# A change to a kernel

A Trainium2 kernel in Tile for eight cores. Each change is traced through the code before it is run; then its result is given, and at the end why.

## The inputs

From the reference program:

~~~python
kernel_name = 'mk_sandwich_d2_jaxref_r8_ad9cd8'
~~~

The reference program's inputs, by name, type and shape, before any split over the cores:

~~~text
L0_attn_x: bfloat16 [1, 2048, 128]
L0_attn_W_qkv: bfloat16 [128, 384]
L0_attn_b_qkv: bfloat16 [384]
L0_attn_W_proj: bfloat16 [128, 128]
L0_attn_b_proj: bfloat16 [128]
L0_ffn_wi: bfloat16 [512, 128]
L0_ffn_bi: bfloat16 [512]
L0_ffn_wo: bfloat16 [128, 512]
L0_ffn_bo: bfloat16 [128]
L0_ffn_lora_A: bfloat16 [8, 16, 128]
L0_ffn_lora_B: bfloat16 [8, 512, 16]
L0_ffn_gate_w: bfloat16 [8, 128]
L0_ffn_gate_b: bfloat16 [8]
L1_attn_Wq: bfloat16 [128, 1024]
L1_attn_Wkv: bfloat16 [128, 2048]
L1_attn_Wo: bfloat16 [1024, 128]
L1_attn_bo: bfloat16 [128]
L1_attn_pre_proj: bfloat16 [16, 16]
L1_attn_post_proj: bfloat16 [16, 16]
L1_attn_mem_k: bfloat16 [16, 16, 64]
L1_attn_mem_v: bfloat16 [16, 16, 64]
L1_ffn_ln_w: bfloat16 [128]
L1_ffn_ln_b: bfloat16 [128]
L1_ffn_router_w: bfloat16 [128, 8]
L1_ffn_gate_w: bfloat16 [8, 128, 256]
L1_ffn_up_w: bfloat16 [8, 128, 256]
L1_ffn_down_w: bfloat16 [8, 256, 128]
L1_ffn_sh_gate: bfloat16 [128, 256]
L1_ffn_sh_up: bfloat16 [128, 256]
L1_ffn_sh_down: bfloat16 [256, 128]
~~~

## The kernel

This version passes the check below. Parts that the changes do not touch are left out, as marked.

~~~python
import math
import ml_dtypes
import numpy as np
import concourse.bass as bass
from concourse import mybir
ALU = mybir.AluOpType
AF = mybir.ActivationFunctionType
AX = mybir.AxisListType
BF = mybir.dt.bfloat16
F16 = mybir.dt.float16
F32 = mybir.dt.float32
ALL = [list(range(8))]
STAGE = 9
FULL = 128
NEG = -59904.0
TOPK = 64
PROBES = 5
MAXDEV = 16.0
MAXSUM = 6e4
BIG = 1e30
MKB = 4
FOLD = {3: ((14, 13),), 1: ((9, 8), (7,))}
def on_act(it, r):
    return r > 1 and it in (15, 12) or r > 0 and it in (11, 10) or r == 1 and it in (9, 8)
def _norm_isf(p):
    lo, hi = -8.0, 8.0
    for _ in range(80):
        m = (lo + hi) / 2
        if 0.5 * math.erfc(m / math.sqrt(2)) > p:
            lo = m
        else:
            hi = m
    return (lo + hi) / 2
def _consts():
    bf = ml_dtypes.bfloat16
    ident = np.eye(128, dtype=np.float32)
# ... lines 37 to 55 left out
    iota8 = np.tile(np.arange(8, dtype=np.float32), (128, 1))
    zt = np.zeros((128, 32), np.float32)
    gt = np.zeros((128, 32), np.float32)
    for it in range(16):
# ... lines 60 to 66 left out
    iota_e = np.tile((np.arange(128) // 16).astype(np.float32), (128, 1))
    cf = np.concatenate([ident, bmask, bmask16, iota8, zt, gt, short, iota_e], 1).astype(np.float32)
    return ident.astype(bf), cb, cs, cf
def input_shard_spec():
    ax = ("core_a", "core_b", "hbm")
    return {
        "L0_attn_x": (None, ax, None),
        "L1_attn_pre_proj": (None, ax),
        "L1_attn_mem_v": (ax, None, None),
    }
def kernel(tc, ins, outs):
    nc = tc.nc
    v, s, g, te = nc.vector, nc.scalar, nc.gpsimd, nc.tensor
# ... lines 80 to 86 left out
    with ExitStack() as es:
# ... lines 88 to 91 left out
        eps = cst.tile([128, 2], F32, name="eps")
        g.memset(eps[:], 1e-5)
        epss = cst.tile([128, 2], F32, name="epss")
        g.memset(epss[:], 1e-10)
        ones_r = cst.tile([1, 128], BF, name="ones_r")
        g.memset(ones_r[:], 1.0)
        neg1 = cst.tile([128, 1], F32, name="neg1")
        g.memset(neg1[:], -1.0)
        ones256 = cst.tile([1, 256], BF, name="ones256")
        g.memset(ones256[:], 1.0)
        ones_c = cst.tile([128, 1], BF, name="ones_c")
        g.memset(ones_c[:], 1.0)
        s.preload_act_table_set("natural_log_exp_and_others")
        x_bf = act.tile([128, 2, 128], BF, name="x_bf")
        nc.sync.dma_start(out=x_bf[:], in_=ins["L0_attn_x"][0].rearrange("(p t) d -> p t d", t=2))
        ident = cst.tile([128, 128], BF, name="ident")
        nc.scalar.dma_start(out=ident[:], in_=ci_d[:, :])
        ident = ident[:]
        wqkv = wp.tile([128, 384], BF, name="wqkv")
        nc.sync.dma_start(out=wqkv[:], in_=ins["L0_attn_W_qkv"][:, :])
        qkvb = cst.tile([1, 384], BF, name="qkvb")
        nc.sync.dma_start(out=qkvb[:], in_=ins["L0_attn_b_qkv"].rearrange("(o f) -> o f", o=1))
        cb = cst.tile([128, cb_np.shape[1]], BF, name="cb")
        nc.sync.dma_start(out=cb[:], in_=cb_d[:, :])
        wq_n = wp.tile([128, 1024], BF, name="wq_n")
        nc.sync.dma_start(out=wq_n[:], in_=ins["L1_attn_Wq"][:, :])
        cf = cst.tile([128, cf_np.shape[1]], F32, name="cf")
        nc.sync.dma_start(out=cf[:], in_=cf_d[:, :])
        cs = cst.tile([16, cs_np.shape[1]], BF, name="cs")
        nc.sync.dma_start(out=cs[:], in_=cs_d[:, :])
        pre_n = wp.tile([16, 2], BF, name="pre_n")
        nc.sync.dma_start(out=pre_n[:], in_=ins["L1_attn_pre_proj"][:, :])
        wi_n = wp.tile([128, 4, 128], BF, name="wi_n")
        nc.sync.dma_start(out=wi_n[:], in_=ins["L0_ffn_wi"].rearrange("(c p) d -> p c d", p=128))
        wo_n = wp.tile([128, 512], BF, name="wo_n")
        nc.sync.dma_start(out=wo_n[:], in_=ins["L0_ffn_wo"][:, :])
        wk_n = wp.tile([128, 1024], BF, name="wk_n")
        nc.sync.dma_start(out=wk_n[:], in_=ins["L1_attn_Wkv"][:, 0:1024])
        la_n = wp.tile([128, 128], BF, name="la_n")
        nc.sync.dma_start(out=la_n[:], in_=ins["L0_ffn_lora_A"].rearrange("e r d -> (e r) d"))
        gw_n = wp.tile([8, 128], BF, name="gw_n")
        nc.sync.dma_start(out=gw_n[:], in_=ins["L0_ffn_gate_w"][:, :])
        lb_n = wp.tile([128, 4, 8, 16], BF, name="lb_n")
        for c in range(4):
            nc.gpsimd.dma_start(out=lb_n[:, c, :, :], in_=ins["L0_ffn_lora_B"][:, c * 128:(c + 1) * 128, :].rearrange("e p r -> p e r"))
        brow = cst.tile([7, 128], BF, name="brow")
# ... lines 138 to 141 left out
        rows = cst.tile([1, 128 * 2 + 8], BF, name="rows")
# ... lines 143 to 147 left out
        wv_n = wp.tile([128, 128], BF, name="wv_n")
# ... lines 149 to 153 left out
        mk_n = wp.tile([16, 16, 64], BF, name="mk_n")
        nc.sync.dma_start(out=mk_n[:], in_=ins["L1_attn_mem_k"].rearrange("h m d -> m h d"))
        mvx = wp.tile([32, 2, 65], BF, name="mvx")
        g.memset(mvx[:], 0.0)
        mv1 = wp.tile([16, 65], BF, name="mv1")
# ... lines 159 to 162 left out
        wo1 = wp.tile([128, 8, 128], BF, name="wo1")
        rw = wp.tile([128, 8], BF, name="rw")
        gw = wp.tile([128, 9, 256], BF, name="gw")
        uw = wp.tile([128, 9, 256], BF, name="uw")
        dw = wp.tile([128, 9, 2, 128], BF, name="dw")
        def late_weights(after):
            loads = [(wo1[:], ins["L1_attn_Wo"].rearrange("(c p) d -> p c d", p=128)),
                     (rw[:], ins["L1_ffn_router_w"][:, :]),
                     (gw[:, 0:8, :], ins["L1_ffn_gate_w"].rearrange("e h i -> h e i")),
                     (gw[:, 8, :], ins["L1_ffn_sh_gate"][:, :]),
                     (uw[:, 0:8, :], ins["L1_ffn_up_w"].rearrange("e h i -> h e i")),
                     (uw[:, 8, :], ins["L1_ffn_sh_up"][:, :])]
            for c in range(2):
                loads.append((dw[:, 0:8, c, :], ins["L1_ffn_down_w"][:, c * 128:(c + 1) * 128, :].rearrange("e p h -> p e h")))
                loads.append((dw[:, 8, c, :], ins["L1_ffn_sh_down"][c * 128:(c + 1) * 128, :]))
            for dst, src in loads:
                corner = dst[0:1, 0, 0:1] if len(dst.shape) == 3 else dst[0:1, 0:1]
                g.tensor_copy(corner, after)
                nc.sync.dma_start(out=dst, in_=src)
        PE_, ACT_, DVE_ = mybir.EngineType.PE, mybir.EngineType.Activation, mybir.EngineType.DVE
        def ln_stats(src, eps_=None):
            st = sm.tile([128, 2, 6], F32, name="lnst")
            mv = sm.tile([128, 2, 2], F32, name="lnmv")
            rs = sm.tile([128, 2], F32, name="lnrs")
# ... lines 187 to 196 left out
            cen = sm.tile([128, 2, 128], F32, name="cen")
# ... lines 198 to 200 left out
        def ln(dst, src, a=0):
            cen, rs = ln_stats(src)
            for t in range(2):
                v.tensor_scalar(dst[:, t, a:128], cen[:, t, a:128], rs[:, t:t + 1], None, op0=ALU.mult)
        def ln_add(dst, src, res, eps_=None):
            cen, rs = ln_stats(src, eps_)
            for t in range(2):
                v.scalar_tensor_tensor(dst[:, t, :], cen[:, t, :], rs[:, t:t + 1], res[:, t, :], op0=ALU.mult, op1=ALU.add)
        def allgather(dst, src):
            with tc.collective(replica_groups=ALL, shared_outs=[dst], sems=1) as cc:
                (recv,) = cc.sems
                inc = cc.remote_dma_broadcast_einops(dst, src, remote_sem=recv, repeat="R p f -> S p R f")
                cc.wait_inc(recv, inc, acquire=[dst])
        def dump(t3):
            act = es.enter_context(tc.sbuf_pool(name="dump", bufs=1))
            ob = t3
            if t3.dtype != BF:
                ob = act.tile([128, 2, 128], BF, name="dumpb")
                v.tensor_copy(ob[:], t3[:])
            oa = act.tile([128, 8, 256], BF, name="dumpa")
            allgather(oa[:], ob[:].rearrange("p t d -> p (t d)"))
            nc.sync.dma_start(
                out=out.rearrange("o (r p t) d -> p (o r) t d", r=8, t=2),
                in_=oa[:].rearrange("p r (t d) -> p r t d", t=2))
        bcol = cst.tile([128, 8], F32, name="bcol")
        x1 = act.tile([128, 2, 128], F32, name="x1")
        x2 = act.tile([128, 2, 128], F32, name="x2")
        x3 = act.tile([128, 2, 128], F32, name="x3")
        h3T = act.tile([128, 384], BF, name="h3T")
        xT = act.tile([128, 8, 384], BF, name="xT")
        Gk = act.tile([128, 2, 128], BF, name="Gk")
        Mk = act.tile([128, 32], BF, name="Mk")
        wvt = act.tile([128, 128], BF, name="wvt")
        with tc.psum_pool(name="ps1", bufs=1) as ps, tc.sbuf_pool(name="lt", bufs=1) as lt:
            def trans(src3, name, dst=None):
                p = ps.tile([128, 2, 128], BF, name="trp", bufs=1)
                for t in range(2):
                    te.transpose(p[:, t, :], src3[:, t, :], ident)
                if dst is None:
                    d = act.tile([128, 256], BF, name=name)
                    s.activation(d[:], p[:].rearrange("p t d -> p (t d)"), AF.Copy)
                    return d
                s.activation(dst.rearrange("f (p t) -> f t p", t=2), p[:], AF.Copy)
            def keep_warm(src, n, tag="pi"):
                p = ps.tile([128, 512], F32, name=tag, bufs=4 if tag == "pi" else 1)
                for _ in range(n):
                    te.matmul(p[:, 0:src.shape[-1]], lhsT=ident, rhs=src, start=True, stop=True, skip_group_check=True)
            with tc.manual_schedule(engines={PE_, ACT_, DVE_}):
                h1 = act.tile([128, 2, 128], BF, name="h1")
                ln(h1, x_bf)
                kp = ps.tile([128, 2, 128], F32, name="pb")
                vp = ps.tile([128, 2, 128], F32, name="pi", bufs=4)
                qp = ps.tile([128, 256], F32, name="pa")
                for t in range(2):
                    te.matmul(kp[:, t, :], lhsT=ones_r[:], rhs=qkvb[:, 128:256], start=(t == 0), stop=False, skip_group_check=True)
                    te.matmul(kp[:, t, :], lhsT=ones_r[:], rhs=ones_r[:], start=False, stop=False, skip_group_check=True)
                    te.matmul(vp[:, t, :], lhsT=ones_r[:], rhs=qkvb[:, 256:384], start=(t == 0), stop=False, skip_group_check=True)
                te.matmul(qp[:], lhsT=qkvb[:, 0:128], rhs=ones256[:], start=True, stop=False)
                te.matmul(qp[:], lhsT=ones_r[:], rhs=ones256[:], start=False, stop=False)
                h1T = trans(h1, "h1T")
                for t in range(2):
                    te.matmul(kp[:, t, :], lhsT=h1T[:, t * 128:(t + 1) * 128], rhs=wqkv[:, 128:256], start=False, stop=True, skip_group_check=True)
                for t in range(2):
                    te.matmul(vp[:, t, :], lhsT=h1T[:, t * 128:(t + 1) * 128], rhs=wqkv[:, 256:384], start=False, stop=True, skip_group_check=True)
                te.matmul(qp[:], lhsT=wqkv[:, 0:128], rhs=h1T[:], start=False, stop=True)
                ke = lt.tile([128, 2, 128], F32, name="ke")
                s.activation(ke[:], kp[:], AF.Exp, bias=neg1[:])
                vx = lt.tile([128, 2, 129], BF, name="vx")
                g.memset(vx[:, :, 128:129], 1.0)
                v.tensor_copy(vx[:, :, 0:128], vp[:])
                pk = lt.tile([128, 2, 128], BF, name="pk")
                v.scalar_tensor_tensor(pk[:], ke[:], 1.0, kp[:], op0=ALU.min, op1=ALU.max)
                qe = lt.tile([128, 256], F32, name="qe")
                s.activation(qe[:], qp[:], AF.Exp, bias=neg1[:])
                pq = lt.tile([128, 256], BF, name="pq")
                v.scalar_tensor_tensor(pq[:], qe[:], 1.0, qp[:], op0=ALU.min, op1=ALU.max)
                sWq = lt.tile([128, 2, 8, 128], BF, name="sWq")
                WkT = lt.tile([128, 8, 128], BF, name="WkT")
                sc = ps.tile([128, 8, 2], F32, name="trp")
                for c in range(8):
                    te.matmul(sc[:, c, :], lhsT=sel[0:16, c * 128:(c + 1) * 128], rhs=pre_n[:], start=True, stop=True)
                scs = wp.tile([128, 8, 2], F32, name="scs")
                v.tensor_scalar(scs[:], sc[:], 0.125, None, op0=ALU.mult)
                wiT = lt.tile([128, 4, 128], BF, name="wiT")
                lbT = lt.tile([128, 4, 128], BF, name="lbT")
                woT = lt.tile([128, 4, 128], BF, name="woT")
                gwT = wp.tile([128, 8], BF, name="gwT")
                laT = wp.tile([128, 128], BF, name="laT")
                def flip(dst, src):
                    p = ps.tile([128, 4, 128], BF, name="pi", bufs=4)
                    for c in range(4):
                        te.transpose(p[:, c, :], src(c), ident)
                    s.activation(dst[:], p[:], AF.Copy)
                def scaled_wq(hf):
                    p = ps.tile([128, 4, 128], F32, name="pi", bufs=4)
                    for c in range(4):
                        te.matmul(p[:, c, :], lhsT=wq_n[:, (hf * 4 + c) * 128:(hf * 4 + c + 1) * 128], rhs=dmat, start=True, stop=True)
                    return p
                def scale_wq(hf, p):
                    for k in range(2):
                        v.tensor_tensor(sWq[:, k, hf * 4:hf * 4 + 4, :], p[:], scs[:, hf * 4:hf * 4 + 4, k:k + 1].to_broadcast([128, 4, 128]), op=ALU.mult)
                def flip_wk(hf):
                    p = ps.tile([128, 4, 128], F32, name="pi", bufs=4)
                    for c in range(4):
                        te.matmul(p[:, c, :], lhsT=wk_n[:, (hf * 4 + c) * 128:(hf * 4 + c + 1) * 128], rhs=dmat, start=True, stop=True)
                    s.activation(WkT[:, hf * 4:hf * 4 + 4, :], p[:], AF.Copy)
                wq0 = scaled_wq(0)
                kv = ps.tile([128, 129], F32, name="misc")
                for t in range(2):
                    te.matmul(kv[:], lhsT=pk[:, t, :], rhs=vx[:, t, :], start=(t == 0), stop=(t == 1))
                kvm = lt.tile([128, 128], F32, name="kvm")
                kvc = act.tile([128, 9], F32, name="kvc")
                s.activation(kvc[:, 8:9], kv[:, 128:129], AF.Copy)
                v.tensor_tensor(kvm[:], kv[:, 0:128], bmask, op=ALU.mult)
                v.tensor_reduce(kvc[:, 0:8], kvm[:].rearrange("p (h m) -> p m h", m=8), axis=AX.X, op=ALU.add)
            kvg = lt.tile([128, 8, 9], F32, name="kvg")
            allgather(kvg[:], kvc[:])
            with tc.manual_schedule(engines={PE_, ACT_, DVE_}):
                scale_wq(0, wq0)
                flip(wiT, lambda c: wi_n[:, c, :])
                scale_wq(1, scaled_wq(1))
                flip(woT, lambda c: wo_n[:, c * 128:(c + 1) * 128])
                flip_wk(0)
                kvs = act.tile([128, 9], F32, name="kvs")
                v.tensor_reduce(kvs[:], kvg[:].rearrange("p r f -> p f r"), axis=AX.X, op=ALU.add)
                kvb = act.tile([128, 144], BF, name="kvb")
                v.tensor_tensor(kvb[:, 0:128].rearrange("p (h m) -> p h m", m=8), bmask.rearrange("p (h m) -> p h m", m=8),
                                kvs[:, 0:8].unsqueeze(1).to_broadcast([128, 16, 8]), op=ALU.mult)
                v.tensor_scalar(kvb[:, 128:144], bmask16, kvs[:, 8:9], None, op0=ALU.mult)
                ap_ = ps.tile([128, 2, 144], F32, name="pa")
                for t in range(2):
                    te.matmul(ap_[:, t, :], lhsT=pq[:, t * 128:(t + 1) * 128], rhs=kvb[:], start=True, stop=True)
                wtp = ps.tile([128, 136], BF, name="trp")
                te.transpose(wtp[:, 0:128], la_n[:], ident)
                te.transpose(wtp[:, 128:136], gw_n[:], ident[0:8, 0:8])
                flip(lbT, lambda c: lb_n[:, c, :, :].rearrange("p e r -> p (e r)"))
                flip_wk(1)
                bp = ps.tile([128, 8], BF, name="misc")
                te.transpose(bp[:, 0:7], brow[0:7, :], ident[0:7, 0:7])
                warm = sWq[:, 0, 0:4, :].rearrange("p c d -> p (c d)")
                keep_warm(warm, 12)
                den = act.tile([128, 2, 16], F32, name="den")
                v.tensor_scalar(den[:], ap_[:, :, 128:144], 1e-6, None, op0=ALU.add)
                v.reciprocal(den[:], den[:])
                at = lt.tile([128, 2, 128], F32, name="at")
                for t in range(2):
                    v.tensor_tensor(at[:, t, :].rearrange("p (h m) -> p h m", m=8), ap_[:, t, 0:128].rearrange("p (h m) -> p h m", m=8),
                                    den[:, t, :].unsqueeze(2).to_broadcast([128, 16, 8]), op=ALU.mult)
                v.tensor_copy(laT[:], wtp[:, 0:128])
                v.tensor_copy(gwT[:], wtp[:, 128:136])
                v.tensor_copy(bcol[:, 0:7], bp[:, 0:7])
                ln_add(x1, at, x_bf)
                h2 = act.tile([128, 2, 128], BF, name="h2")
                ln(h2, x1)
                h2T = trans(h2, "h2T")
                lg = ps.tile([128, 2, 8], F32, name="misc")
                for t in range(2):
                    te.matmul(lg[:, t, :], lhsT=ones_r[:], rhs=gb_r, start=(t == 0), stop=False, skip_group_check=True)
                    te.matmul(lg[:, t, :], lhsT=h2T[:, t * 128:(t + 1) * 128], rhs=gwT[:], start=False, stop=True, skip_group_check=True)
                hap = ps.tile([128, 2, 128], F32, name="pb")
                for t in range(2):
                    te.matmul(hap[:, t, :], lhsT=h2T[:, t * 128:(t + 1) * 128], rhs=laT[:], start=True, stop=True)
                ips = []
                for c in range(4):
                    ip = ps.tile([128, 2, 256], F32, name="pi", bufs=4)
                    ips.append(ip)
                    for j in range(2):
                        te.matmul(ip[:, j, :], lhsT=wiT[:, c, :], rhs=h2T[:], start=(j == 0), stop=False, skip_group_check=True)
                two_r = act.tile([1, 128], BF, name="two_r")
                g.memset(two_r[:], 2.0)
                fp = ps.tile([128, 2, 128], F32, name="pa")
                for t in range(2):
                    te.matmul(fp[:, t, :], lhsT=two_r[:], rhs=bo0_r, start=(t == 0), stop=False, skip_group_check=True)
                lgs = act.tile([128, 2, 8], F32, name="lgs")
                m8 = act.tile([128, 2, 8], F32, name="m8")
                i8 = act.tile([128, 2, 8], mybir.dt.uint32, name="i8")
                i8f = act.tile([128, 2, 8], F32, name="i8f")
                ex = act.tile([128, 2, 8], F32, name="ex")
                nm = act.tile([128, 2], F32, name="nm")
                vs = act.tile([128, 2], F32, name="vs")
                e2 = act.tile([128, 2], F32, name="e2")
# ... lines 382 to 391 left out
                hAm = lt.tile([128, 2, 2, 128], BF, name="hAm")
                for j in range(2):
                    for t in range(2):
                        v.scalar_tensor_tensor(hAm[:, t, j, :], iota_e, i8f[:, t, j:j + 1], hap[:, t, :], op0=ALU.is_equal, op1=ALU.mult)
                v.tensor_reduce(vs[:], ex[:], axis=AX.X, op=ALU.add)
                v.tensor_tensor(e2[:], ex[:, :, 0], ex[:, :, 1], op=ALU.add)
                v.reciprocal(e2[:], e2[:])
# ... lines 399 to 401 left out
                hAp = ps.tile([128, 2, 256], BF, name="trp")
                for j in range(2):
                    for t in range(2):
                        te.transpose(hAp[:, j, t * 128:(t + 1) * 128], hAm[:, t, j, :], ident)
                hAT = lt.tile([128, 2, 256], BF, name="hAT")
                s.activation(hAT[:, 0, :], hAp[:, 0, :], AF.Copy)
                v.tensor_copy(hAT[:, 1, :], hAp[:, 1, :])
                rl = lt.tile([128, 4, 2, 256], BF, name="rl")
                for c in range(4):
                    for j in range(2):
                        te.matmul(ips[c][:, j, :], lhsT=lbT[:, c, :], rhs=hAT[:, j, :], start=False, stop=True, skip_group_check=True)
                    if c % 2 == 0:
                        s.activation(rl[:, c, :, :], ips[c][:], AF.Relu, bias=bcol[:, 1 + c:2 + c])
                    else:
                        v.tensor_scalar(rl[:, c, :, :], ips[c][:], bcol[:, 1 + c:2 + c], 0.0, op0=ALU.add, op1=ALU.max)
                for c in range(4):
                    for t in range(2):
                        for j in range(2):
                            te.matmul(fp[:, t, :], lhsT=rl[:, c, j, t * 128:(t + 1) * 128], rhs=woT[:, c, :], start=False,
                                      stop=(c == 3 and j == 1), skip_group_check=True)
                keep_warm(warm, 14)
                ln_add(x2, fp, x1, vs)
                h3 = act.tile([128, 2, 128], BF, name="h3")
# ... lines 425 to 427 left out
                m2 = ps.tile([128, 128], F32, name="pb")
                for t in range(2):
                    te.matmul(m2[:], lhsT=h3[:, t, :], rhs=h3[:, t, :], start=(t == 0), stop=(t == 1))
                v.tensor_scalar(h3T[:, 256:384], m2[:], 1.0 / 256, None, op0=ALU.mult)
            allgather(xT[:], h3T[:])
            with tc.manual_schedule(engines={PE_, ACT_, DVE_}):
                mkp = ps.tile([128, 8, 16], BF, name="trp")
                for c in range(8):
                    te.transpose(mkp[:, c, :], mk_n[:, 2 * c:2 * c + 2, :].rearrange("m h d -> m (h d)"), ident[0:16, 0:16])
                mkT = wp.tile([128, 8, 16], BF, name="mkT")
                v.tensor_copy(mkT[:], mkp[:])
                gp = ps.tile([128, 2, 128], F32, name="pi", bufs=4)
                for k in range(2):
                    for c in range(8):
                        te.matmul(gp[:, k, :], lhsT=sWq[:, k, c, :], rhs=WkT[:, c, :], start=(c == 0), stop=(c == 7))
                s.activation(Gk[:], gp[:], AF.Copy)
                mp = ps.tile([128, 32], F32, name="misc")
                for k in range(2):
                    for c in range(8):
                        te.matmul(mp[:, k * 16:k * 16 + 16], lhsT=sWq[:, k, c, :], rhs=mkT[:, c, :], start=(c == 0), stop=(c == 7))
                v.tensor_copy(Mk[:], mp[:])
                wvp = ps.tile([128, 128], F32, name="trp")
                te.matmul(wvp[:], lhsT=dmat, rhs=wv_n[:], start=True, stop=True)
                v.tensor_copy(wvt[:], wvp[:])
                keep_warm(warm, 4)
        def xs(a, b):
            r = a // 256
            return xT[:, r, a - 256 * r:b - 256 * r]
        def xs2(a, b):
            return xT[:, a // 256:b // 256, 0:256]
        Qt = act.tile([128, 2, 2048], F16, name="Qt")
        Vx = act.tile([128, 16, 2, 65], BF, name="Vx")
        g.memset(Vx[:, :, :, 64:65], 1.0)
        g.memset(mvx[0:16, 0, 64:65], 1.0)
        onesm = act.tile([32, 1], BF, name="onesm")
        g.memset(onesm[:], 1.0)
        nc.sync.dma_start(out=mvx[16:32, 1, 64:65], in_=onesm[16:32, :])
        t0, sg, gs, mu, T = [{gi: act.tile([128, 8 if gi > 1 else 24], F32, name=f"{nm}{gi}") for gi in (3, 1)}
                             for nm in ("t0_", "sg", "gs", "mu", "T")]
        def part(d, gi):
            return d[3][:] if gi == 3 else d[1][:, 8 * gi:8 * gi + 8]
        M2 = act.tile([128, 128], F16, name="M2")
        pre = es.enter_context(tc.sbuf_pool(name="pre", bufs=2))
# ... lines 471 to 474 left out
        WT = [16 + 128 * (it + 1) for it in range(16)]
        S16 = {}
        for it in range(16):
            for h in range(2):
                S16[it, h] = sp.tile([128, WT[it]], F16, name=f"S{it}_{h}")
        oT = act.tile([128, 2048], BF, name="oT")
        with tc.psum_pool(name="ps3", bufs=1) as ps:
            def big(shape, dt=F32):
                return ps.tile(shape, dt, name="big", bufs=3)
            mp = big([128, 128])
            for r in range(8):
                te.matmul(mp[:], lhsT=ident, rhs=xT[:, r, 256:384], start=(r == 0), stop=(r == 7))
            v.tensor_scalar(M2[:], mp[:], 0.125, None, op0=ALU.mult)
            late_weights(M2[0:1, 0:1])
            def guess(b):
                c0, c1 = 512 * b, 512 * b + 512
                p = big([128, 2, 512])
                for h in range(2):
                    te.matmul(p[:, h, :], lhsT=Gk[:, h, :], rhs=xs2(c0, c1), start=True, stop=True)
                s.activation(Qt[:, :, c0:c1], p[:], AF.Copy)
                yield
                p = big([128, 2, 512])
                for h in range(2):
                    te.matmul(p[:, h, :], lhsT=M2[:], rhs=Qt[:, h, c0:c1], start=True, stop=True)
                prod = pre.tile([128, 2, 512], BF, name="prod")
                v.tensor_tensor(prod[:], p[:], Qt[:, :, c0:c1], op=ALU.mult)
                yield
                st = ps.tile([128, 2, 8], F32, name="acc0", bufs=1)
                for q in range(4):
                    for h in range(2):
                        u = 2 * q + h
                        te.matmul(st[:, 0, u:u + 1], lhsT=Qt[:, h, c0 + q * 128:c0 + (q + 1) * 128], rhs=M2[:, 0:1], start=True, stop=True)
                        te.matmul(st[:, 1, u:u + 1], lhsT=prod[:, h, q * 128:(q + 1) * 128], rhs=ones_c[:], start=True, stop=True)
                f = slice(8 * b, 8 * b + 8)
                mu_, sg_, t0_, gs_, T_ = [part(d, b) for d in (mu, sg, t0, gs, T)]
                v.tensor_copy(mu_, st[:, 0, :])
                v.tensor_tensor(sg_, mu_, mu_, op=ALU.mult)
                v.tensor_tensor(sg_, st[:, 1, :], sg_, op=ALU.subtract)
                v.tensor_scalar(sg_, sg_, 1e-20, None, op0=ALU.max)
                s.activation(sg_, sg_, AF.Ln)
                s.activation(sg_, sg_, AF.Exp, scale=0.5)
                v.tensor_tensor(t0_, sg_, zt[:, f], op=ALU.mult)
                v.tensor_tensor(T_, t0_, mu_, op=ALU.add)
                g.tensor_tensor(t0_, t0_, mu_, op=ALU.add)
                g.tensor_tensor(gs_, sg_, gt[:, f], op=ALU.mult)
                yield
            def values(q):
                p = big([128, 4, 2, 64])
                for t in range(4):
                    a = (q * 4 + t) * 128
                    te.matmul(p[:, t, :, :], lhsT=xs(a, a + 128), rhs=wvt[:], start=True, stop=True)
                s.activation(Vx[:, q * 4:q * 4 + 4, :, 0:64], p[:], AF.Copy)
            def scores(it, h):
                n = 128 * (it + 1)
                lq = Qt[:, h, it * 128:(it + 1) * 128]
                for c0 in range(0, n, 1024):
                    cw = min(1024, n - c0)
                    p = big([128, 1024])
                    for b0 in range(0, cw, 512):
                        bw = min(512, cw - b0)
                        last = c0 + b0 + bw == n
                        if last:
                            te.matmul(p[:, b0 + bw - 128:b0 + bw], lhsT=ident, rhs=negm, start=True, stop=False, skip_group_check=True)
                        k0 = c0 + b0
                        for k in range(k0, k0 + bw, 256) if bw % 256 else [None]:
                            if k is None:
                                te.matmul(p[:, b0:b0 + bw], lhsT=lq, rhs=xs2(k0, k0 + bw), start=not last, stop=True, skip_group_check=True)
                            else:
                                kw = min(256, k0 + bw - k)
                                te.matmul(p[:, b0 + k - k0:b0 + k - k0 + kw], lhsT=lq, rhs=xs(k, k + kw),
                                          start=not last, stop=True, skip_group_check=True)
                    ew = cw
                    if c0 + cw == n and cw < 1024:
                        te.matmul(p[:, cw:cw + 16], lhsT=xs(it * 128, it * 128 + 128), rhs=Mk[:, h * 16:h * 16 + 16],
                                  start=(cw % 512 == 0), stop=True, skip_group_check=True)
                        ew = cw + 16
                    s.activation(S16[it, h][:, c0:c0 + ew], p[:, 0:ew], AF.Copy)
                if n % 1024 == 0:
                    p = big([128, 16])
                    te.matmul(p[:], lhsT=xs(it * 128, it * 128 + 128), rhs=Mk[:, h * 16:h * 16 + 16], start=True, stop=True)
                    s.activation(S16[it, h][:, n:n + 16], p[:], AF.Copy)
            junk = act.tile([128, 2064], F16, name="junk")
            junka = act.tile([128, 2064], mybir.dt.int8, name="junka")
            T00 = act.tile([128, 2], F32, name="T00")
            def exact_rows(h):
                S = S16[0, h]
                mm = sm.tile([128, 8], F32, name="xm")
                w2 = sm.tile([128, 144], F16, name="xw")
# ... lines 563 to 568 left out
                mn = sm.tile([128, 144], F32, name="xmn")
                v.tensor_scalar(mn[:], S[:], -30000.0, 60000.0 * 2, op0=ALU.is_lt, op1=ALU.mult)
                v.tensor_tensor(mn[:], mn[:], S[:], op=ALU.add)
                lo = sm.tile([128, 1], F32, name="xlo")
                v.tensor_reduce(lo[:], mn[:], axis=AX.X, op=ALU.min)
                v.tensor_tensor(lo[:], lo[:], mm[:, 7:8], op=ALU.max)
                sl = sm.tile([128, 1], F32, name="xsl")
                v.tensor_scalar(sl[:], sg[1][:, h:h + 1], 0.002, None, op0=ALU.mult)
                v.tensor_tensor(T00[:, h:h + 1], lo[:], sl[:], op=ALU.subtract)
            good = act.tile([128, 64], F32, name="good")
            dev = act.tile([128, 32], F32, name="dev")
            def settle(r, b, cnt):
                if r == PROBES - 1:
                    f = slice(24, 32) if b == 3 else slice(0, 24)
                    g.tensor_scalar(dev[:, f], cnt, -float(TOPK), 1.0, op0=ALU.add, op1=ALU.mult)
                    g.tensor_tensor(dev[:, f], dev[:, f], dev[:, f], op=ALU.mult)
                    g.tensor_scalar(good[:, f], dev[:, f], MAXDEV * MAXDEV, 1.0, op0=ALU.is_le, op1=ALU.mult)
            nfold = [0]
            def search(b):
                lo_it, n = (12, 8) if b == 3 else (0, 24)
                its = [it for it in range(lo_it + n // 2 - 1, lo_it - 1, -1) if it > 0]
                cp = act.tile([128, 2, n], F32, name=f"cp{b}")
                L = act.tile([128, 2, n], F32, name=f"L{b}")
                tp = act.tile([128, 2, n], F32, name=f"tp{b}")
                m = act.tile([128, 2, n], F32, name=f"m{b}")
                d = act.tile([128, n], F32, name=f"d{b}")
                w = act.tile([128, n], F32, name=f"w{b}")
# ... lines 596 to 600 left out
                for r in range(PROBES):
                    for it in its:
                        if it == 7 and r < 2:
                            yield
                        if r > 1 and any(it in f for f in FOLD[b]):
                            continue
                        W = WT[it]
                        for h in range(2):
                            q = 2 * (it - lo_it) + h
                            if on_act(it, r):
                                s.activation(junka[:, 0:W], S16[it, h][:], AF.Sign, bias=T[b][:, q:q + 1], scale=-1.0, accum_out=cp[:, 0, q:q + 1])
                            else:
                                v.tensor_scalar(junk[:, 0:W], S16[it, h][:], T[b][:, q:q + 1], None, op0=ALU.is_ge, op1=ALU.add,
                                                accum_out=cp[:, 0, q:q + 1])
                    for f in FOLD[b] if r > 1 else ():
                        q0, nq = 2 * (f[-1] - lo_it), 2 * len(f)
                        nfold[0] += 1
                        fs = ps.tile([128, 4, 128], F32, name=f"acc{nfold[0] % 2}", bufs=1)
                        first = True
                        for it in f:
                            W = WT[it]
                            for h in range(2):
                                q = 2 * (it - lo_it) + h
                                mk = mkp.tile([128, 2064], BF, name="mk")
                                v.tensor_scalar(mk[:, 0:W], S16[it, h][:], T[b][:, q:q + 1], None, op0=ALU.is_ge)
                                for c in range(0, W, 128):
                                    cw = min(128, W - c)
                                    te.matmul(fs[:, q - q0, 0:cw], lhsT=ident, rhs=mk[:, c:c + cw], start=first, stop=(c + 128 >= W),
                                              skip_group_check=True)
                                    first = False
                        v.tensor_reduce(cp[:, 0, q0:q0 + nq], fs[:, 0:nq, :], axis=AX.X, op=ALU.add)
                    for it in its:
                        if on_act(it, r):
# ... lines 634 to 652 left out
                    u = sm.tile([128, 2, n], F32, name=f"u{b}")
# ... lines 654 to 678 left out
            def attend(gi):
                i0 = gi * 512
                tp = ps.tile([8, 128], F32, name="big", bufs=3)
                te.transpose(tp[:], part(T, gi), identf)
                tr = sm.tile([8, 128], F16, name="tr")
                s.activation(tr[:], tp[:], AF.Copy, scale=-1.0)
                for h in range(2):
                    nc.sync.dma_start(out=Qt[0:1, h, i0:i0 + 512], in_=tr[h::2, :])
                yield
                accs = {}
                def av(h, lhs, it, rhs, last):
                    new = h not in accs
                    if new:
                        accs[h] = ps.tile([128, 4, 65], F32, name=f"acc{h}", bufs=1)
                    te.matmul(accs[h][:, it - 4 * gi, :], lhsT=lhs, rhs=rhs, start=new, stop=last, skip_group_check=True)
                def post(p, np_, n, tag=""):
                    E = ep.tile([np_, 1024 if not tag else 512], F16, name="E" + tag, bufs=2 if tag else 3)
                    s.activation(E[0:np_, 0:n], p, AF.Exp)
                    if not tag:
                        nunit[0] += 1
                        if True:
                            M = ep.tile([128, 1024], F16, name="A")
                            v.tensor_scalar(M[:, 0:n], E[:, 0:n], 1.0, None, op0=ALU.is_ge)
                            B = ep.tile([128, 1024], F16, name="B")
                            v.tensor_tensor(B[:, 0:n], M[:, 0:n], E[:, 0:n], op=ALU.mult)
                            return (B,)
                    A = ep.tile([np_, 1024 if not tag else 512], F16, name="A" + tag, bufs=2 if tag else 3)
                    v.tensor_scalar(A[0:np_, 0:n], E[0:np_, 0:n], 1.0, None, op0=ALU.max)
                    B = ep.tile([np_, 1024 if not tag else 512], F16, name="B" + tag, bufs=2 if tag else 3)
                    v.tensor_scalar(B[0:np_, 0:n], E[0:np_, 0:n], 1.0, 1.0, op0=ALU.is_ge, op1=ALU.subtract)
                    return A, B
                p = ps.tile([128, 1024], F32, name="big", bufs=3)
                te.matmul(p[0:32, 0:512], lhsT=Mk[:], rhs=xs2(i0, i0 + 512), start=True, stop=False)
                for h in range(2):
                    te.matmul(p[0:32, 0:512], lhsT=msel[0:1, 32 * h:32 * h + 32], rhs=Qt[0:1, h, i0:i0 + 512], start=False, stop=(h == 1))
                AB = post(p[0:32, 0:512], 32, 512, "m")
                ob = ep.tile([128, 4, 128], BF, name="ob", bufs=2)
                yield
                for h in range(2):
                    for X in AB:
                        for it in range(4 * gi, 4 * gi + 4):
                            av(h, X[0:32, (it - 4 * gi) * 128:(it - 4 * gi + 1) * 128], it, mvx[:, h, :], False)
                    segs = [[(2 * a, 0, 512), (2 * a + 1, 512, 512)] for a in range(2 * gi)]
                    b = 4 * gi
                    segs.append([(b, 0, 512), (b + 1, 512, 384), (b + 3, 896, 128)])
                    segs.append([(b + 2, 0, 256)])
                    for unit in segs:
                        p = ps.tile([128, 1024], F32, name="big", bufs=3)
                        n = 0
                        for jb, o, w in unit:
                            diag = jb >= b
                            if diag:
                                te.matmul(p[:, o:o + 128], lhsT=ident, rhs=negT, start=True, stop=False, skip_group_check=True)
                            te.matmul(p[:, o:o + w], lhsT=xs(jb * 128, (jb + 1) * 128), rhs=Qt[:, h, i0 + 512 - w:i0 + 512],
                                      start=not diag, stop=True, skip_group_check=True)
                            n = max(n, o + w)
                        terms = post(p[:, 0:n], 128, n)
                        for jb, o, w in unit:
                            for X in terms:
                                for q in range(w // 128):
                                    it = 4 * gi + 4 - w // 128 + q
                                    last = X is terms[-1] and jb == max(it if it < b + 3 else b + 2, b if it == b else 0)
                                    av(h, X[:, o + q * 128:o + (q + 1) * 128], it, Vx[:, jb, h, :], last)
                        yield
                    rc = sm.tile([128, 4], F32, name="rc")
                    v.reciprocal(rc[:], accs[h][:, :, 64])
                    v.tensor_scalar(good[:, 32 + 8 * gi + 4 * h:36 + 8 * gi + 4 * h], rc[:], 1.0 / MAXSUM, None, op0=ALU.is_ge)
                    v.tensor_tensor(ob[:, :, h * 64:h * 64 + 64], accs[h][:, :, 0:64], rc[:].unsqueeze(2).to_broadcast([128, 4, 64]), op=ALU.mult)
                yield
                op_ = ps.tile([128, 4, 128], BF, name="big", bufs=3)
                for q in range(4):
                    te.transpose(op_[:, q, :], ob[:, q, :], ident)
                s.activation(oT[:, i0:i0 + 512], op_[:].rearrange("p q f -> p (q f)"), AF.Copy)
            def emit_scores(gi):
                for it in range(4 * gi + 3, 4 * gi - 1, -1):
                    for h in range(2):
                        scores(it, h)
            def step(gen, n=1):
                for _ in range(n):
                    next(gen, None)
            def drain(gen):
                for _ in gen:
                    pass
            s3, s1 = [search(b) for b in (3, 1)]
            def sc(*its):
                for it in its:
                    for h in range(2):
                        scores(it, h)
            g3, g2, g1, g0 = [guess(b) for b in (3, 2, 1, 0)]
            step(g3)
            scores(15, 0)
            step(g3, 2)
            scores(15, 1)
            for gen, it in ((g2, 14), (g1, 13), (g0, 12)):
                step(gen)
                scores(it, 0)
                step(gen)
                scores(it, 1)
                step(gen)
            step(s3)
            sc(11, 10, 9, 8)
            step(s1)
# ... lines 781 to 802 left out
            for k, a in enumerate(seq):
                nxt = seq[k + 1] if k < 3 else None
                step(a, left[k])
                if nxt is not None:
# ... lines 807 to 812 left out
            gm = act.tile([128, 1], BF, name="gm")
            v.tensor_reduce(gm[:], good[:], axis=AX.X, op=ALU.min)
            gp = ps.tile([1, 1], F32, name="big", bufs=3)
            gmm = te.matmul(gp[:], lhsT=gm[:], rhs=ones_c[:], start=True, stop=True)
            spin = ps.tile([128, 512], F32, name="big", bufs=3)
            with tc.issue_after(gmm.ins):
                for _ in range(7):
                    te.matmul(spin[:], lhsT=ident, rhs=Qt[:, 0, 0:512], start=True, stop=True, skip_group_check=True)
            gi32 = act.tile([1, 1], mybir.dt.int32, name="gi32")
            v.tensor_copy(gi32[:], gp[:])
            ngood = nc.values_load(gi32[0:1, 0:1], min_val=0, max_val=128)
            with tc.If(ngood < FULL):
                lo = act.tile([128, 32], F32, name="slo")
                hi = act.tile([128, 32], F32, name="shi")
                mid = act.tile([128, 32], F32, name="smid")
                cn = act.tile([128, 32], F32, name="scn")
                dl = act.tile([128, 32], F32, name="sdl")
                nmx = act.tile([128, 32], F32, name="snmx")
                tiles = [(it, h) for it in range(16) for h in range(2)]
                for u, (it, h) in enumerate(tiles):
                    v.tensor_reduce(nmx[:, u:u + 1], S16[it, h][:], axis=AX.X, op=ALU.max)
                v.memset(lo[:], -59000.0)
                v.tensor_scalar(hi[:], nmx[:], 1.0, None, op0=ALU.add)
                v.tensor_scalar(nmx[:], nmx[:], -1.0, None, op0=ALU.mult)
                with tc.For_i(0, 40, 1):
                    v.tensor_tensor(mid[:], lo[:], hi[:], op=ALU.add)
                    v.tensor_scalar(mid[:], mid[:], 0.5, None, op0=ALU.mult)
                    for u, (it, h) in enumerate(tiles):
                        v.tensor_scalar(junk[:, 0:WT[it]], S16[it, h][:], mid[:, u:u + 1], None, op0=ALU.is_ge, op1=ALU.add,
                                        accum_out=cn[:, u:u + 1])
                    v.tensor_scalar(cn[:], cn[:], TOPK - 0.5, None, op0=ALU.is_ge)
# ... lines 844 to 849 left out
                for it in range(16):
                    ob = ep.tile([128, 4, 128], BF, name="ob", bufs=2)
                    for h in range(2):
                        u, W, n = 2 * it + h, WT[it], 128 * (it + 1)
                        s.activation(junk[:, 0:W], S16[it, h][:], AF.Exp, bias=nmx[:, u:u + 1])
                        P = mkp.tile([128, 2064], BF, name="mk")
                        v.scalar_tensor_tensor(P[:, 0:W], S16[it, h][:], lo[:, u:u + 1], junk[:, 0:W], op0=ALU.is_ge, op1=ALU.mult)
                        acc = ps.tile([128, 65], F32, name=f"acc{h}", bufs=1)
                        for b0 in range(0, it + 1, 8):
                            nb = min(8, it + 1 - b0)
                            pt = ps.tile([128, 8, 128], BF, name="big", bufs=3)
                            for j in range(nb):
                                te.transpose(pt[:, j, :], P[:, (b0 + j) * 128:(b0 + j + 1) * 128], ident)
                            pts = ep.tile([128, 1024], F16, name="A")
                            s.activation(pts[:, 0:nb * 128], pt[:, 0:nb, :].rearrange("p j r -> p (j r)"), AF.Copy)
                            for j in range(nb):
                                te.matmul(acc[:], lhsT=pts[:, j * 128:(j + 1) * 128], rhs=Vx[:, b0 + j, h, :], start=(b0 + j == 0), stop=False)
                        pt = ps.tile([16, 128], BF, name="big", bufs=3)
                        te.transpose(pt[:], P[:, n:W], ident)
                        pts = ep.tile([16, 512], F16, name="Am", bufs=2)
                        s.activation(pts[:, 0:128], pt[:], AF.Copy)
                        te.matmul(acc[:], lhsT=pts[:, 0:128], rhs=mv1[:] if h else mvx[0:16, 0, :], start=False, stop=True)
                        rc = sm.tile([128, 4], F32, name="rc")
                        v.reciprocal(rc[:, 0:1], acc[:, 64:65])
                        v.tensor_scalar(ob[:, 0, h * 64:h * 64 + 64], acc[:, 0:64], rc[:, 0:1], None, op0=ALU.mult)
                    pt = ps.tile([128, 128], BF, name="big", bufs=3)
# ... lines 876 to 879 left out
        oG = act.tile([128, 8, 256], BF, name="oG")
        with tc.psum_pool(name="ps4", bufs=1) as ps:
            def trans(src3, name):
                p = ps.tile([128, 2, 128], BF, name="misc", bufs=1)
                for t in range(2):
                    te.transpose(p[:, t, :], src3[:, t, :], ident)
                return p
            spin = ps.tile([128, 512], F32, name="spin", bufs=1)
            def keep_warm(src, n):
                for _ in range(n):
                    te.matmul(spin[:, 0:src.shape[-1]], lhsT=ident, rhs=src, start=True, stop=True, skip_group_check=True)
# ... lines 891 to 894 left out
            with tc.manual_schedule(engines={PE_, ACT_, DVE_}):
                yp = ps.tile([128, 2, 128], F32, name="pa")
# ... lines 897 to 905 left out
                h4 = act.tile([128, 2, 128], F32, name="h4")
                h5 = act.tile([128, 2, 128], BF, name="h5")
                st = sm.tile([128, 2, 6], F32, name="lnst")
                mv = sm.tile([128, 2, 2], F32, name="lnmv")
                r2 = sm.tile([128, 2, 2], F32, name="lnr2")
# ... lines 911 to 918 left out
                cen = act.tile([128, 2, 128], F32, name="cen")
# ... lines 920 to 924 left out
                xf = act.tile([128, 256], BF, name="xf")
                v.tensor_scalar(xf[:], xp[:].rearrange("p t d -> p (t d)"), bcol[:, 5:6], bcol[:, 6:7], op0=ALU.mult, op1=ALU.add)
                lg = ps.tile([128, 2, 8], F32, name="misc")
                for t in range(2):
                    te.matmul(lg[:, t, :], lhsT=xf[:, t * 128:(t + 1) * 128], rhs=rw[:], start=True, stop=True)
                hm = act.tile([128, 9, 2, 256], BF, name="hm")
                sl = act.tile([128, 2, 2, 256], BF, name="sl")
                gpp = ps.tile([128, 2, 256], F32, name="pg")
                for c in range(2):
                    te.matmul(gpp[:, c, :], lhsT=gw[:, 8, c * 128:(c + 1) * 128], rhs=xf[:], start=True, stop=True)
                up8 = ps.tile([128, 2, 256], F32, name="pu", bufs=2)
# ... lines 936 to 938 left out
                m8 = act.tile([128, 2, 8], F32, name="m8b")
                i8 = act.tile([128, 2, 8], mybir.dt.uint32, name="i8b")
                i8f = act.tile([128, 2, 8], F32, name="i8fb")
                wm = act.tile([128, 2, 8], BF, name="wm")
                ts_ = act.tile([128, 2], F32, name="tsc")
                lgs = act.tile([128, 2, 8], F32, name="lgs2")
# ... lines 945 to 955 left out
                wmp = ps.tile([8, 256], BF, name="misc")
# ... lines 957 to 959 left out
                wmT = act.tile([8, 256], BF, name="wmT")
                v.tensor_copy(wmT[:], wmp[:])
                bm = act.tile([128, 8, 256], BF, name="bm")
                xe = act.tile([128, 8, 256], BF, name="xe")
                on = act.tile([128, 8, 256], BF, name="on")
                def spread(e2_):
                    bp2 = ps.tile([128, 2, 256], F32, name="pb", bufs=2)
                    two = slice(2 * e2_, 2 * e2_ + 2)
                    for q in range(2):
                        e = 2 * e2_ + q
                        te.matmul(bp2[:, q, :], lhsT=esel[0:8, e * 128:(e + 1) * 128], rhs=wmT[:], start=True, stop=True)
                    s.activation(bm[:, two, :], bp2[:], AF.Copy)
                    v.tensor_tensor(xe[:, two, :], bm[:, two, :], xf[:].unsqueeze(1).to_broadcast([128, 2, 256]), op=ALU.mult)
                fp = ps.tile([128, 2, 128], F32, name="pa")
                def down(e, first, last):
                    for t in range(2):
                        for c in range(2):
                            te.matmul(fp[:, t, :], lhsT=hm[:, e, c, t * 128:(t + 1) * 128], rhs=dw[:, e, c, :], start=(first and t == 0 and c == 0),
                                      stop=(last and c == 1), skip_group_check=True)
                gpp = ps.tile([128, 2, 256], F32, name="pg")
                upp = ps.tile([128, 2, 256], F32, name="pu", bufs=2)
                def project(dst, w, e):
                    for c in range(2):
                        te.matmul(dst[:, c, :], lhsT=w[:, e, c * 128:(c + 1) * 128], rhs=xe[:, e, :], start=(e == 0 and c == 0),
                                  stop=(e == 7), skip_group_check=True)
# ... lines 985 to 1001 left out
                hr = act.tile([128, 2, 256], BF, name="hr")
# ... lines 1003 to 1010 left out
                r4 = act.tile([128, 2, 128], F32, name="r4")
                v.tensor_tensor(r4[:], fp[:], h4[:], op=ALU.add)
                x4 = act.tile([128, 2, 128], BF, name="x4")
# ... lines 1014 to 1016 left out
~~~

## The check

Each version is built for the chip and then run in the instruction-level simulator with its race detector on. The run must end, and the outputs must be finite and agree with the reference within bounds. A version can fail by a data race, a semaphore race, a deadlock, NaN or inf, wrong values, a read of memory that it has not written, or a refusal by the build. The simulator fills memory that was never written with NaN and refuses most reads of bytes that still belong to an earlier tile. Tile gives a tile its slot at its first write; tiles of one tag take their slots in the order in which the code first writes them, while other ready work may be reordered; a deadlock over slots is found when the kernel is built. The race detector takes semaphore waits and drains, with what follows from them, as order. Queue order serves between TensorE's matmuls and transposes, except in the row-tile case below; on another engine it does not order a compute instruction's write after an earlier compute instruction's read, whatever the distance. It also counts as data races, when nothing orders them, two engines on one PSUM bank and 32-partition quadrant, reads included; two matmuls from different row tiles of one tiling mode into one bank and quadrant; and two Pool instructions in which different Q7 cores both read or both write the same 16 partitions, the cores being counted from each operand's start partition. A wait on an engine's compute instruction covers its earlier compute instructions. Most reads of SBUF or PSUM bytes last written under another tensor's name are refused, padding included.

## Change 1, to the kernel above

~~~diff
--- before.py
+++ after.py
@@ -296,9 +296,9 @@
                     for c in range(4):
                         te.matmul(p[:, c, :], lhsT=wq_n[:, (hf * 4 + c) * 128:(hf * 4 + c + 1) * 128], rhs=dmat, start=True, stop=True)
                     return p
-                def scale_wq(hf, p):
+                def scale_wq(eng, hf, p):
                     for k in range(2):
-                        v.tensor_tensor(sWq[:, k, hf * 4:hf * 4 + 4, :], p[:], scs[:, hf * 4:hf * 4 + 4, k:k + 1].to_broadcast([128, 4, 128]), op=ALU.mult)
+                        eng.tensor_tensor(sWq[:, k, hf * 4:hf * 4 + 4, :], p[:], scs[:, hf * 4:hf * 4 + 4, k:k + 1].to_broadcast([128, 4, 128]), op=ALU.mult)
                 def flip_wk(hf):
                     p = ps.tile([128, 4, 128], F32, name="pi", bufs=4)
                     for c in range(4):
@@ -312,13 +312,14 @@
                 kvc = act.tile([128, 9], F32, name="kvc")
                 s.activation(kvc[:, 8:9], kv[:, 128:129], AF.Copy)
                 v.tensor_tensor(kvm[:], kv[:, 0:128], bmask, op=ALU.mult)
-                v.tensor_reduce(kvc[:, 0:8], kvm[:].rearrange("p (h m) -> p m h", m=8), axis=AX.X, op=ALU.add)
+                kvr = v.tensor_reduce(kvc[:, 0:8], kvm[:].rearrange("p (h m) -> p m h", m=8), axis=AX.X, op=ALU.add)
             kvg = lt.tile([128, 8, 9], F32, name="kvg")
             allgather(kvg[:], kvc[:])
             with tc.manual_schedule(engines={PE_, ACT_, DVE_}):
-                scale_wq(0, wq0)
+                with tc.issue_after(kvr.ins):
+                    scale_wq(v, 0, wq0)
                 flip(wiT, lambda c: wi_n[:, c, :])
-                scale_wq(1, scaled_wq(1))
+                scale_wq(g, 1, scaled_wq(1))
                 flip(woT, lambda c: wo_n[:, c * 128:(c + 1) * 128])
                 flip_wk(0)
                 kvs = act.tile([128, 9], F32, name="kvs")
@@ -481,11 +482,12 @@
         with tc.psum_pool(name="ps3", bufs=1) as ps:
             def big(shape, dt=F32):
                 return ps.tile(shape, dt, name="big", bufs=3)
-            mp = big([128, 128])
-            for r in range(8):
-                te.matmul(mp[:], lhsT=ident, rhs=xT[:, r, 256:384], start=(r == 0), stop=(r == 7))
-            v.tensor_scalar(M2[:], mp[:], 0.125, None, op0=ALU.mult)
-            late_weights(M2[0:1, 0:1])
+            def second_moment():
+                mp = big([128, 128])
+                for r in range(8):
+                    te.matmul(mp[:], lhsT=ident, rhs=xT[:, r, 256:384], start=(r == 0), stop=(r == 7))
+                v.tensor_scalar(M2[:], mp[:], 0.125, None, op0=ALU.mult)
+                late_weights(M2[0:1, 0:1])
             def guess(b):
                 c0, c1 = 512 * b, 512 * b + 512
                 p = big([128, 2, 512])
@@ -524,7 +526,7 @@
                     a = (q * 4 + t) * 128
                     te.matmul(p[:, t, :, :], lhsT=xs(a, a + 128), rhs=wvt[:], start=True, stop=True)
                 s.activation(Vx[:, q * 4:q * 4 + 4, :, 0:64], p[:], AF.Copy)
-            def scores(it, h):
+            def scores(it, h, share=False):
                 n = 128 * (it + 1)
                 lq = Qt[:, h, it * 128:(it + 1) * 128]
                 for c0 in range(0, n, 1024):
@@ -548,7 +550,10 @@
                         te.matmul(p[:, cw:cw + 16], lhsT=xs(it * 128, it * 128 + 128), rhs=Mk[:, h * 16:h * 16 + 16],
                                   start=(cw % 512 == 0), stop=True, skip_group_check=True)
                         ew = cw + 16
-                    s.activation(S16[it, h][:, c0:c0 + ew], p[:, 0:ew], AF.Copy)
+                    if share and c0:
+                        v.tensor_copy(S16[it, h][:, c0:c0 + ew], p[:, 0:ew])
+                    else:
+                        s.activation(S16[it, h][:, c0:c0 + ew], p[:, 0:ew], AF.Copy)
                 if n % 1024 == 0:
                     p = big([128, 16])
                     te.matmul(p[:], lhsT=xs(it * 128, it * 128 + 128), rhs=Mk[:, h * 16:h * 16 + 16], start=True, stop=True)
@@ -766,12 +771,13 @@
                         scores(it, h)
             g3, g2, g1, g0 = [guess(b) for b in (3, 2, 1, 0)]
             step(g3)
-            scores(15, 0)
+            second_moment()
+            scores(15, 0, True)
             step(g3, 2)
-            scores(15, 1)
+            scores(15, 1, True)
             for gen, it in ((g2, 14), (g1, 13), (g0, 12)):
                 step(gen)
-                scores(it, 0)
+                scores(it, 0, it == 14)
                 step(gen)
                 scores(it, 1)
                 step(gen)
~~~

### Trace

1. The diff, hunk by hunk.
 - `scale_wq(eng, hf, p)`: the engine becomes a parameter. It touches `sWq` and `scs` in SBUF, and the tile `p` of tag `pi` (4 slots, pool `ps1`).
 - `kvr = v.tensor_reduce(...)`: keeps the instruction that writes `kvc[:, 0:8]`.
 - `with tc.issue_after(kvr.ins): scale_wq(v, 0, wq0)`: ordering for the two Vector multiplies of half 0.
 - `scale_wq(g, 1, scaled_wq(1))`: half 1 goes to GpSimd.
 - `second_moment()`: wraps the `mp`, `M2` and `late_weights` lines. It touches tag `big` (3 slots), `M2`, and the corners of the late weights.
 - `scores(..., share=False)`: with `share and c0`, the copy of the second chunk into `S16` moves from ScalarE to VectorE.
 - Driver: `second_moment()` comes after the first `step(g3)`; `share` is true for it = 15 (both h) and for (14, 0).

2. `scale_wq(v, 0, wq0)`. With hf = 0 it issues two multiplies, k = 0 and k = 1, reading `p[:]` = `wq0` of shape [128, 4, 128] F32: 4 × 128 × 4 = 2048 bytes, one bank. The other input is `scs[:, 0:4, k:k + 1]` broadcast to [128, 4, 128], and the output is `sWq[:, k, 0:4, :]` in bf16. Only one tensor input is in PSUM, because `scs` comes from `wp.tile`, an SBUF tile written earlier by `v.tensor_scalar(scs[:], sc[:], 0.125, ...)`. Is the engine legal here? Vector reads PSUM and SBUF and writes SBUF, so half 0 is the old instruction unchanged.

3. `issue_after(kvr.ins)`. The block traces only instructions on Vector, which is the engine of `kvr`. The edge runs from an earlier instruction to later ones: the reduce precedes the multiplies in the code already. Could it close a cycle? The reduce depends on `kvm`, which depends on `kv` (tag `misc`), which depends on `pk` and `vx`. None of these reads `sWq` or needs the slot of `wq0` released. In code order `pi` has been taken by `vp` and `wq0`, two of four slots. No cycle arises. The use of `.ins` on a returned object has its counterpart in `gmm.ins`.

4. `scale_wq(g, 1, scaled_wq(1))`. First the argument: `scaled_wq(1)` allocates `p = ps.tile([128, 4, 128], F32, name="pi", bufs=4)`. The pool is `tc.psum_pool(name="ps1", bufs=1) as ps`, so the tile lies in PSUM. Four matmuls write `p[:, c, :]` for c = 0 to 3, from `wq_n[:, 512:640]` up to `wq_n[:, 896:1024]`, and the tile is returned. Inside `scale_wq`, `eng` is `g`, and `v, s, g, te = nc.vector, nc.scalar, nc.gpsimd, nc.tensor` makes `g` the GpSimd engine. For k = 0 the instruction is `g.tensor_tensor(sWq[:, 0, 4:8, :], p[:], scs[:, 4:8, 0:1].to_broadcast([128, 4, 128]), op=ALU.mult)`; for k = 1 the same with `sWq[:, 1, 4:8, :]` and `scs[:, 4:8, 1:2]`.

5. Is operand `p[:]` legal for GpSimd? The Trainium skill, in "PSUM — Partial Sum Buffer", says that GpSimd can neither read nor write PSUM, and that any GpSimd operation with a PSUM operand fails the back end's verifier. Is there any route by which the operand is not in PSUM? `scaled_wq` returns the tile itself, with no copy to SBUF between, and the matmul that writes it can only have PSUM as its output. Could the instruction be rerouted to another engine? It is issued on `nc.gpsimd` explicitly, and automatic choice of engine belongs to `nc.any` alone. The question stays open in no direction: both trips, k = 0 and k = 1, carry an illegal operand, on every schedule.

6. Do the printed GpSimd operations of the kernel keep to SBUF? `g.tensor_tensor(t0_, t0_, mu_, op=ALU.add)` and `g.tensor_tensor(gs_, sg_, gt[:, f], op=ALU.mult)` take `act` and constant tiles; `g.tensor_copy(corner, after)` takes `M2`, an `act` tile. The new multiply is the first printed GpSimd operation with a `ps` tile.

7. The remaining places. `second_moment()` is called after `step(g3)`. The first stage of `guess(3)` reads `Gk` and `xs2(1536, 2048)` and writes `Qt[:, :, 1536:2048]`; it does not read `M2`. The first reader of `M2` in `guess(3)` is its second stage, `lhsT=M2[:]`, reached by `step(g3, 2)` after `second_moment()` has been traced. So `M2` is written before it is read. `scores(15, 0, True)` lies between and reads `Qt`, `xT` and `Mk` only. `late_weights` still runs after the write of `M2`, and its GpSimd copy reads `M2[0:1, 0:1]` from SBUF.

8. Slots of `big`. The new order of first writes is: the `Qt` product of block 3 (4096 bytes, two banks), `mp`, then the two chunks of (15, 0). Each tile is released by its own evacuation (`s.activation` into `Qt`, `v.tensor_scalar` into `M2`, the copies into `S16`), and none of these waits for a later `big` tile. Three slots of two banks plus `acc0` and `acc1` make 8 banks, as before. No deadlock follows.

9. `share` in `scores`. For it = 15, n = 2048 and c0 takes 0 and 1024. At c0 = 0 the condition `share and c0` is false, so ScalarE copies columns 0:1024. At c0 = 1024, cw = 1024 and ew = 1024; the condition `cw < 1024` is false, so Vector copies `S16[15, h][:, 1024:2048]`. Columns 2048:2064 follow from the separate `p` because 2048 % 1024 = 0. For it = 14, n = 1920: the second chunk has cw = 896 and ew = 912, which Vector writes to 1024:1936, and WT[14] = 16 + 1920 = 1936. All columns are covered.

10. Vector reads the F32 `p` in PSUM and writes F16 in SBUF; the rule on narrow writes concerns PSUM outputs, so this is legal. The two copies of one `S16` tile come from different `big` slots and write disjoint columns. Tile orders each copy after its matmuls and before the reuse of its slot. This place closes.

11. Weighing. The `second_moment` move, the `issue_after` block and the shared copies close on the printed lines. The GpSimd multiply of half 1 reads a PSUM tile in both of its trips. That does not depend on timing and is met when the kernel is built, before any simulation of values or races. The forecast is a refusal by the build at `scale_wq(g, 1, scaled_wq(1))`.

Verdict before the run: the build refuses it (chance of passing: 2 in 100).

### Result

The version was refused by the build.

~~~text
ValueError: I-296 (InstTensorTensor): ins[0], tensor 'pi_291', is in PSUM, which the Pool engine (nc.gpsimd) cannot read or write, and the compiler refuses it. Issue this instruction on nc.vector or nc.scalar, or give it a tensor in SBUF
~~~

## Trying a fix

Steps 4 and 5 of the trace found this fault. The message's ins[0], tensor 'pi_291', is the tag `pi` tile that `scaled_wq(1)` returns, and the Pool engine is the `g` passed in `scale_wq(g, 1, scaled_wq(1))`. A repair has to issue both multiplies on an engine that reads PSUM.

~~~diff
--- before.py
+++ after.py
@@ -320,5 +320,5 @@
                     scale_wq(v, 0, wq0)
                 flip(wiT, lambda c: wi_n[:, c, :])
-                scale_wq(g, 1, scaled_wq(1))
+                scale_wq(v, 1, scaled_wq(1))
                 flip(woT, lambda c: wo_n[:, c * 128:(c + 1) * 128])
                 flip_wk(0)
~~~

With `v` both halves multiply on VectorE, which reads the `pi` tile in PSUM and writes `sWq` in SBUF, as the passing kernel did. The `issue_after` block, `second_moment()` and the shared copies stay. They rest on the trace's slot count for `big` and on orderings that Tile adds; the build stopped before they were tested, so a second fault could show there, most likely around the edge from `kvr` or the left-out lines. That risk is small. Chance of passing: 88 in 100.

The patched version passed the check.

The run confirms that the refusal is gone and that the patched version passes in the simulator; it was not run on a chip. The patch cures the fault: no Pool instruction reads the `pi` tile any longer. It gives up the move of half 1 to GpSimd, so `eng` is `v` in both calls. The try said that a repair has to issue both multiplies on an engine that reads PSUM; that is too strict, because the message also allows giving GpSimd a tensor in SBUF, which here would need a copy by VectorE or ScalarE first. The `issue_after`, `second_moment()` and `share` hunks ran together, and none of them is proven alone.

## Why change 1 failed

The deciding rule is that GpSimd cannot access PSUM. It comes from the message and equally from the Trainium skill's page "PSUM — Partial Sum Buffer". The kernel before the change used `v.tensor_tensor` for both halves, and Vector may read one tensor input from PSUM; that choice of engine protected the operand.

On a chip. The build refuses this version, so no program exists and nothing reaches a chip.

The trace in hindsight. The steps that decided it were 4 and 5, and both hold. Two side remarks in the trace are too narrow, and neither changes the verdict. Step 7 says that `scores(15, 0, True)` reads `Qt`, `xT` and `Mk` only, but its last chunk also reads `ident` and `negm` in the masking matmul; it still does not read `M2`. Step 8 lists only two `big` tiles for (15, 0) and leaves out the separate 16-column `p`, which step 9 names and which its own copy into `S16` releases in the same way. The recounts hold: 2048 bytes for `wq0`, `wq_n[:, 512:640]` to `wq_n[:, 896:1024]` for half 1, and 912 columns ending at 1936 = WT[14]. The patched version passed with the hunks on `issue_after`, `second_moment` and `share` unaltered, so the check found nothing in those places, which steps 3 and 7 to 10 had closed.

To carry over. When an elementwise instruction is moved to GpSimd by passing the engine as a parameter, trace each operand back to the pool that allocated it: a tile from a PSUM pool, such as the one that `scaled_wq` returns, is out of GpSimd's reach, so an instruction that reads it must stay on an engine that can access PSUM, unless VectorE or ScalarE first copies the tile to SBUF.
